# A change to a kernel

A Trainium2 kernel in Tile for eight cores. Each change is traced through the code before it is run; then its result is given, and at the end why.

## The inputs

From the reference program:

~~~python
kernel_name = 'mk_seq_preln_d1_jaxref_r4_37a244'
_drawn_inputs = setup_float32
def setup_float32(seed: int=0):
    np.random.seed(seed)
    _w = jnp.asarray
    def _L0_attn_setup():
        import jax, jax.numpy as jnp
        import numpy as np
        EPS = 1e-06
        def _feature_map(x):
            return jax.nn.elu(x) + 1.0
        key = jax.random.key(0)
        ks = jax.random.split(key, 4)
        B, L, C = (4, 2048, 256)
        s = 1.0 / np.sqrt(C)
        x = jax.random.normal(ks[0], (B, L, C), dtype=jnp.float32)
        Wq = jax.random.normal(ks[1], (C, C), dtype=jnp.float32) * s
        Wk = jax.random.normal(ks[2], (C, C), dtype=jnp.float32) * s
        Wv = jax.random.normal(ks[3], (C, C), dtype=jnp.float32) * s
        bq = jnp.zeros((C,), jnp.float32)
        bk = jnp.zeros((C,), jnp.float32)
        bv = jnp.zeros((C,), jnp.float32)
        return {'x': x, 'Wq': Wq, 'bq': bq, 'Wk': Wk, 'bk': bk, 'Wv': Wv, 'bv': bv}
    _L0_attn_in = _L0_attn_setup()
    def _L0_ffn_setup():
        import jax, jax.numpy as jnp
        import numpy as np
        D_MODEL = 256
        NUM_EXPERTS = 8
        HIDDEN = 1024
        TOP_K = 2
        key = jax.random.key(0)
        ks = jax.random.split(key, 6)
        x = jax.random.normal(ks[0], (2, 256, D_MODEL), dtype=jnp.float32)
        gate_w = jax.random.normal(ks[1], (NUM_EXPERTS, D_MODEL), dtype=jnp.float32) * (1.0 / np.sqrt(D_MODEL))
        w1 = jax.random.normal(ks[2], (NUM_EXPERTS, HIDDEN, D_MODEL), dtype=jnp.float32) * (1.0 / np.sqrt(D_MODEL))
        b1 = jax.random.normal(ks[3], (NUM_EXPERTS, HIDDEN), dtype=jnp.float32) * 0.01
        w2 = jax.random.normal(ks[4], (NUM_EXPERTS, D_MODEL, HIDDEN), dtype=jnp.float32) * (1.0 / np.sqrt(HIDDEN))
        b2 = jax.random.normal(ks[5], (NUM_EXPERTS, D_MODEL), dtype=jnp.float32) * 0.01
        return {'x': x, 'gate_w': gate_w, 'w1': w1, 'b1': b1, 'w2': w2, 'b2': b2}
    _L0_ffn_in = _L0_ffn_setup()
    _d = {'L0_attn_x': _L0_attn_in['x'], 'L0_attn_Wq': _L0_attn_in['Wq'], 'L0_attn_bq': _L0_attn_in['bq'], 'L0_attn_Wk': _L0_attn_in['Wk'], 'L0_attn_bk': _L0_attn_in['bk'], 'L0_attn_Wv': _L0_attn_in['Wv'], 'L0_attn_bv': _L0_attn_in['bv'], 'L0_ffn_gate_w': _L0_ffn_in['gate_w'], 'L0_ffn_w1': _L0_ffn_in['w1'], 'L0_ffn_b1': _L0_ffn_in['b1'], 'L0_ffn_w2': _L0_ffn_in['w2'], 'L0_ffn_b2': _L0_ffn_in['b2']}
    _x0 = _d['L0_attn_x']
    _d['L0_attn_x'] = jax.random.normal(jax.random.fold_in(jax.random.key(0), 1), (1, 4096, 256), dtype=_x0.dtype)
    del _x0
    return _d
def setup_float32(seed=0):
    import zlib
    import numpy as np
    out = dict(_drawn_inputs(seed))
    spreads = {'L0_attn_bq': (0.0, 0.8), 'L0_attn_bk': (0.0, 0.8), 'L0_attn_bv': (0.0, 0.1)}
    factors = {'L0_attn_Wq': 2.801, 'L0_ffn_b1': 8.0, 'L0_ffn_b2': 8.0}
    for name, (base, spread) in spreads.items():
        noise = np.random.default_rng([zlib.crc32(name.encode()), seed]).standard_normal(out[name].shape)
        drawn = base * np.exp(spread * noise) if base else spread * noise
        out[name] = jnp.asarray(drawn.astype(out[name].dtype))
    for name, factor in factors.items():
        out[name] = (out[name] * factor).astype(out[name].dtype)
    return out
def setup_inputs():
    return {k: jnp.asarray(v).astype(jnp.bfloat16) for k, v in setup_float32(0).items()}
~~~

## The kernel

This version passes the check below.

~~~python
import ml_dtypes
import numpy as np
from concourse import mybir
import concourse.bass as bass
from concourse.libnrt import PhysicalAddress, get_dma_mask_from_physical, logical_to_physical_core_id
BF = mybir.dt.bfloat16
F16 = mybir.dt.float16
F32 = mybir.dt.float32
I32 = mybir.dt.int32
U32 = mybir.dt.uint32
ACT = mybir.ActivationFunctionType
ALU = mybir.AluOpType
ET = mybir.EngineType
AX = mybir.AxisListType
G8 = [list(range(8))]
NE = 8
def input_shard_spec():
    c = ("core_a", "core_b", "hbm")
    return {
        "L0_attn_x": (None, c, None),
        "L0_ffn_w1": (c, None, None),
        "L0_ffn_b1": (c, None),
        "L0_ffn_w2": (c, None, None),
    }
def kernel(tc, ins, outs):
    nc = tc.nc
    x = ins["L0_attn_x"]
    out = outs[0]
    with (
        tc.sbuf_pool(name="cst", bufs=1) as cp,
        tc.sbuf_pool(name="ovl", bufs=1) as op,
        tc.psum_pool(name="gen", bufs=6) as gp,
        tc.psum_pool(name="acc", bufs=1) as qp,
    ):
        def bank(dt=F32):
            t = gp.tile([128, 512 if dt == F32 else 1024], dt, name="bank", tag="bank")
            return t
        top = [0]
        def early(name, shape, dt):
            n = 4 if dt == F32 else 2
            for d in shape[1:]:
                n *= d
            t = op.tile(shape, dt, name=name, offset=top[0])
            top[0] += (n + 31) // 32 * 32
            assert top[0] <= 32768
            return t
        RB = 65536
        RC = RB + 16384
        manual = tc.manual_schedule()
        manual.__enter__()
        xs = early("xs", [128, 4, 256], BF)
        wkv = early("wkv", [128, 2, 512], BF)
        w1s = op.tile([128, 8, 256], BF, name="w1s", offset=RB)
        wq = early("wq", [128, 2, 256], BF)
        rows = cp.tile([32, 128], BF, name="rows")
        b1r = early("b1r", [128, 1024], BF)
        w2s = op.tile([128, 2, 1024], BF, name="w2s", offset=RB + 4096)
        bkv = cp.tile([128, 512], BF, name="bkv")
        bqr = cp.tile([128, 256], BF, name="bqr")
        two = cp.tile([128, 128], BF, name="two")
        ones = cp.tile([128, 128], BF, name="ones")
        nc.vector.memset(ones[:], 1.0)
        nc.vector.memset(bkv[:], 0.0)
        nc.vector.memset(bkv[0:2, 0:256], 1.0)
        nc.vector.memset(b1r[:].bitcast(F32), 0.0)
        nc.gpsimd.memset(bqr[:], 0.0)
        nc.gpsimd.memset(bqr[0:2, :], 1.0)
        nc.vector.memset(two[:], 0.0)
        nc.vector.memset(two[0:2, :], 1.0)
        xv = x[0].rearrange("(p i) d -> p i d", p=128)
        w1v = ins["L0_ffn_w1"][0].rearrange("(n p) d -> p n d", p=128)
        for i in range(4):
            (nc.scalar if i == 3 else nc.sync).dma_start(out=xs[:, i, :], in_=xv[:, i, :])
        nc.scalar.preload_act_table_set("natural_log_exp_and_others")
        nc.scalar.dma_start(out=bkv[0:1, 0:256], in_=ins["L0_attn_bk"][:].unsqueeze(0))
        nc.scalar.dma_start(out=bkv[0:1, 256:512], in_=ins["L0_attn_bv"][:].unsqueeze(0))
        nc.sync.dma_start(out=wkv[:, :, 0:256], in_=ins["L0_attn_Wk"].rearrange("(k p) c -> p k c", p=128))
        nc.sync.dma_start(out=wkv[:, :, 256:512], in_=ins["L0_attn_Wv"].rearrange("(k p) c -> p k c", p=128))
        nc.sync.dma_start(out=w1s[:, 0:1, :], in_=w1v[:, 0:1, :])
        nc.sync.dma_start(out=b1r[0:1, :], in_=ins["L0_ffn_b1"][:, :])
        nc.sync.dma_start(out=w2s[:], in_=ins["L0_ffn_w2"][0].rearrange("(m p) h -> p m h", p=128))
        nc.sync.dma_start(out=wq[:], in_=ins["L0_attn_Wq"].rearrange("(k p) c -> p k c", p=128))
        nc.sync.dma_start(out=bqr[0:1, :], in_=ins["L0_attn_bq"][:].unsqueeze(0))
        nc.sync.dma_start(out=w1s[:, 1:8, :], in_=w1v[:, 1:8, :])
        nc.sync.dma_start(out=rows[16:32, :], in_=ins["L0_ffn_gate_w"].rearrange("e (j p) -> (e j) p", p=128))
        nc.sync.dma_start(out=rows[0:16, :], in_=ins["L0_ffn_b2"].rearrange("e (j p) -> (e j) p", p=128))
        one = ones[:]
        eps = cp.tile([128, 1], F32, name="eps")
        nc.vector.memset(eps[:], 1e-5)
        neg1 = cp.tile([128, 1], F32, name="neg1")
        nc.vector.memset(neg1[:], -1.0)
        dif = cp.tile([128, 128], F32, name="dif")
        nc.gpsimd.iota(dif[:], [[1, 128]], base=0, channel_multiplier=-1, allow_small_or_imprecise_dtypes=True)
        ident = cp.tile([128, 128], BF, name="ident")
        nc.vector.tensor_scalar(out=ident[:], in0=dif[:], scalar1=0.0, scalar2=None, op0=ALU.is_equal)
        nident = early("nident", [128, 128], BF)
        nc.vector.tensor_scalar(out=nident[:], in0=ident[:], scalar1=-1.0, scalar2=None, op0=ALU.mult)
        last = early("last", [128, 128], BF)
        nc.vector.memset(last[:], 0.0)
        nc.vector.memset(last[0:1, 127:128], 1.0)
        xn2 = [cp.tile([128, 256], BF, name=f"xn2_{i}") for i in range(4)]
        vaug = early("vaug", [128, 4, 8, 33], BF)
        epr = cp.tile([128, 8], BF, name="epr")
        hi = float(np.asarray(1e-6 / 128, dtype=ml_dtypes.bfloat16))
        nc.gpsimd.memset(epr[0:64, :], hi)
        nc.gpsimd.memset(epr[64:128, :], (1e-6 - 64 * hi) / 64)
        hdif = cp.tile([128, 4], F32, name="hdif")
        nc.gpsimd.iota(hdif[:], [[-32, 4]], base=0, channel_multiplier=1, allow_small_or_imprecise_dtypes=True)
        iota8 = cp.tile([128, 8], F32, name="iota8")
        nc.gpsimd.iota(iota8[:], [[1, 8]], base=0, channel_multiplier=0, allow_small_or_imprecise_dtypes=True)
        iota1 = cp.tile([128, 512], F16, name="iota1")
        nc.gpsimd.iota(iota1[:], [[1, 512]], base=1, channel_multiplier=0, allow_small_or_imprecise_dtypes=True)
        sid = cp.tile([128, 8], F32, name="sid")
        nc.gpsimd.iota(sid[:], [[128, 8]], base=0, channel_multiplier=1, allow_small_or_imprecise_dtypes=True)
        pm = [op.tile([128, 4, 512], BF, name=f"pm{e}", offset=32768 + 4096 * e) for e in range(NE)]
        def clear(*es):
            for e in es:
                nc.gpsimd.memset(pm[e][:].rearrange("p i c -> p (i c)").bitcast(F32), 0.0)
        clear(0, 1, 2, 3)
        pmx = cp.tile([128, 4, 1536], BF, name="pmx")
        cum = cp.tile([128, 9], F32, name="cum")
        nc.gpsimd.memset(cum[:, 0:1], 0.0)
        zer = cp.tile([128, 8], F32, name="zer")
        wte = cp.tile([128, 4, 10], BF, name="wte")
        nc.gpsimd.iota(wte[:, :, 8], [[0, 4]], base=1, channel_multiplier=1, allow_small_or_imprecise_dtypes=True)
        nc.gpsimd.iota(wte[:, :, 9], [[128, 4]], base=0, channel_multiplier=0, allow_small_or_imprecise_dtypes=True)
        nc.gpsimd.memset(zer[:], 0.0)
        for i in range(4):
            nc.gpsimd.memset(xn2[i][:, 255:256], 1.0)
        ypsum = [qp.tile([128, 512], F32, name=f"ypsum{m}") for m in range(2)]
        wide = ones[:].unsqueeze(1).to_broadcast([128, 4, 128])
        for u in range(7):
            nc.tensor.matmul(ypsum[u % 2][:].rearrange("p (a c) -> p a c", a=4), lhsT=one, rhs=wide, start=True, stop=True)
        def rstd(out, tmp, var):
            nc.scalar.activation(out=tmp, in_=var, func=ACT.Ln, bias=eps[:])
            nc.scalar.activation(out=out, in_=tmp, func=ACT.Exp, scale=-0.5)
        st = cp.tile([128, 4, 6], F32, name="st")
        mv = cp.tile([128, 4, 2], F32, name="mv")
        lnv = cp.tile([128, 4], F32, name="lnv")
        rs = cp.tile([128, 4], F32, name="rs")
        xn = early("xn", [128, 4, 256], BF)
        xnt = early("xnt", [128, 2, 512], BF)
        tbs = [bank(BF) for _ in range(2)]
        kps = [bank() for _ in range(2)]
        vps = [bank() for _ in range(2)]
        sqx = cp.tile([128, 256], F32, name="sqx")
        sx = cp.tile([128, 2], F32, name="sx")
        mx2 = cp.tile([128, 1], F32, name="mx2")
        for c, f in enumerate((ACT.Copy, ACT.Square)):
            nc.scalar.activation(out=sqx[:], in_=xs[:, 3, :], func=f, accum_out=sx[:, c:c + 1])
        for i in range(2):
            nc.vector.bn_stats(out=st[:, i, :], in_=xs[:, i, :])
        for i in range(2):
            nc.vector.bn_aggr(out=mv[:, i, :], in_=st[:, i, :])
        nc.vector.scalar_tensor_tensor(out=mx2[:], in0=sx[:, 0:1], scalar=1.0 / 65536.0, in1=sx[:, 0:1], op0=ALU.mult, op1=ALU.mult)
        nc.vector.bn_stats(out=st[:, 2, :], in_=xs[:, 2, :])
        nc.vector.scalar_tensor_tensor(out=mv[:, 3, 1:2], in0=sx[:, 1:2], scalar=1.0 / 256.0, in1=mx2[:], op0=ALU.mult, op1=ALU.subtract)
        nc.vector.bn_aggr(out=mv[:, 2, :], in_=st[:, 2, :])
        nc.vector.tensor_scalar(out=mv[:, 3, 0:1], in0=sx[:, 0:1], scalar1=1.0 / 256.0, scalar2=None, op0=ALU.mult)
        pieces = [(0, 1), (1, 2), (2, 4), (4, 6), (6, 8)]
        w1o = [op.tile([128, 2, hi - lo, 128], BF, name=f"w1o{lo}", offset=RB + 8192 + 512 * lo) for lo, hi in pieces]
        w2o = op.tile([128, 2048], BF, name="w2o", offset=RB + 12288)
        rstd(rs[:, 0:2], lnv[:, 0:2], mv[:, 0:2, 1])
        def bias(ts, b, c):
            nc.tensor.matmul(ts[b][:].rearrange("p (i c) -> p i c", i=2), lhsT=two[:], rhs=bkv[:, c:c + 256].unsqueeze(1).to_broadcast([128, 2, 256]), start=True, stop=False, skip_group_check=True)
        def project(ts, b, c):
            for u in range(2):
                for k in range(2):
                    nc.tensor.matmul(ts[b][:, u * 256:(u + 1) * 256], lhsT=xnt[:, k, b * 256 + u * 128:b * 256 + (u + 1) * 128], rhs=wkv[:, k, c:c + 256], start=False, stop=(k == 1), skip_group_check=True)
        def fold(ps, lo, n):
            v = ps.rearrange("p (k j t) -> p k j t", k=2, j=n)
            for j in range(n):
                nc.tensor.matmul(v[:, :, j, :], lhsT=w1s[:, lo + j, 255:256].to_broadcast([128, 128]), rhs=nident[:].unsqueeze(1).to_broadcast([128, 2, 128]), start=True, stop=False, skip_group_check=True)
                for k in range(2):
                    nc.tensor.matmul(v[:, k, j, :], lhsT=w1s[:, lo + j, k * 128:(k + 1) * 128], rhs=ident[:], start=False, stop=(k == 0), skip_group_check=True)
                nc.tensor.matmul(v[:, 1, j, :], lhsT=last[:], rhs=b1r[:, (lo + j) * 128:(lo + j + 1) * 128], start=False, stop=True, skip_group_check=True)
        def turn_xn(b):
            for u in range(2):
                for k in range(2):
                    nc.tensor.transpose(tbs[b][:, k * 256 + u * 128:k * 256 + u * 128 + 128], xn[:, 2 * b + u, k * 128:(k + 1) * 128], ident[:])
        bias(kps, 0, 0)
        bias(kps, 1, 0)
        rstd(rs[:, 2:4], lnv[:, 2:4], mv[:, 2:4, 1])
        ex = [early(f"ex{b}", [128, 512], BF) for b in range(2)]
        kf = early("kf", [128, 4, 256], BF)
        for i in range(4):
            nc.vector.tensor_scalar(out=xn[:, i, :], in0=xs[:, i, :], scalar1=mv[:, i, 0:1], scalar2=rs[:, i:i + 1], op0=ALU.subtract, op1=ALU.mult)
        for k in range(2):
            nc.tensor.transpose(tbs[0][:, k * 128:(k + 1) * 128], xn[:, 0, k * 128:(k + 1) * 128], ident[:])
        for k in range(2):
            nc.tensor.matmul(ypsum[1][:, k * 128:(k + 1) * 128], lhsT=xn[:, 1, k * 128:(k + 1) * 128], rhs=ident[:], start=True, stop=True)
        bias(vps, 0, 256)
        turn_xn(1)
        for u, src in enumerate((tbs[0], ypsum[1])):
            nc.scalar.activation(out=xnt[:, :, u * 128:(u + 1) * 128], in_=src[:, 0:256].rearrange("p (k t) -> p k t", k=2), func=ACT.Copy)
        nc.vector.tensor_copy(out=xnt[:, :, 256:512], in_=tbs[1][:, 0:512].rearrange("p (k t) -> p k t", k=2))
        project(kps, 0, 0)
        bias(vps, 1, 256)
        project(kps, 1, 0)
        upper = cp.tile([128, 128], BF, name="upper")
        nc.vector.tensor_scalar(out=upper[:], in0=dif[:], scalar1=0.0, scalar2=None, op0=ALU.is_gt)
        nc.vector.memset(vaug[:, :, :, 32:33], 1.0)
        hge = cp.tile([128, 4], F32, name="hge")
        nc.vector.tensor_scalar(out=hge[:], in0=hdif[:], scalar1=0.0, scalar2=None, op0=ALU.is_ge)
        hmask = cp.tile([128, 4], F32, name="hmask")
        nc.vector.scalar_tensor_tensor(out=hmask[:], in0=hdif[:], scalar=32.0, in1=hge[:], op0=ALU.is_lt, op1=ALU.mult)
        kvg = early("kvg", [128, 8, 66], F32)
        w1g = [cp.tile([128, 8, 256 * (hi - lo)], BF, name=f"w1g{lo}") for lo, hi in pieces]
        w2g = [cp.tile([128, 8, 512], BF, name=f"w2g{b}") for b in range(4)]
        coll = tc.collective(replica_groups=G8, shared_outs=[kvg[:], *[w[:] for w in w1g + w2g]], sems=10)
        cc = coll.__enter__()
        incs = {}
        def send(n, dst, src):
            incs[n] = (cc.sems[n], cc.remote_dma_broadcast_einops(dst, src, remote_sem=cc.sems[n], repeat="R p f -> S p R f"), dst)
        def recv(n):
            sem, inc, dst = incs[n]
            cc.wait_inc(sem, inc, acquire=[dst])
        fold(ypsum[0][:, 0:256], 0, 1)
        for b in range(2):
            project(vps, b, 256)
        for b in range(2):
            nc.scalar.activation(out=ex[b][:], in_=kps[b][:], func=ACT.Exp, bias=neg1[:])
            nc.vector.scalar_tensor_tensor(out=kf[:, 2 * b:2 * b + 2, :].rearrange("p i c -> p (i c)"), in0=ex[b][:], scalar=1.0, in1=kps[b][:], op0=ALU.min, op1=ALU.max)
            if b == 0:
                nc.vector.tensor_copy(out=w1o[0][:].rearrange("p k j t -> p (k j t)"), in_=ypsum[0][:, 0:256])
        send(1, w1g[0][:], w1o[0][:].rearrange("p k j t -> p (k j t)"))
        clear(4, 5)
        for b in range(2):
            nc.scalar.activation(out=vaug[:, 2 * b:2 * b + 2, :, 0:32], in_=vps[b][:].rearrange("p (i h c) -> p i h c", i=2, h=8), func=ACT.Copy)
        qf = [early(f"qf{h}", [128, 512], BF) for h in range(2)]
        exq = [early(f"exq{hh}", [128, 512], BF) for hh in range(2)]
        qps = []
        def query(hh):
            ps = bank()
            qps.append(ps)
            nc.tensor.matmul(ps[:].rearrange("p (a c) -> p a c", a=4), lhsT=bqr[:, hh * 128:(hh + 1) * 128], rhs=wide, start=True, stop=False)
            for k in range(2):
                nc.tensor.matmul(ps[:], lhsT=wq[:, k, hh * 128:(hh + 1) * 128], rhs=xnt[:, k, :], start=False, stop=(k == 1))
            nc.scalar.activation(out=exq[hh][:], in_=ps[:], func=ACT.Exp, bias=neg1[:])
        query(0)
        kvp = ypsum[1]
        for i in range(4):
            for hh in range(2):
                nc.tensor.matmul(kvp[:, hh * 256:hh * 256 + 132], lhsT=kf[:, i, hh * 128:(hh + 1) * 128], rhs=vaug[:, i, 4 * hh:4 * hh + 4, :].rearrange("p h c -> p (h c)"), start=(i == 0 and hh == 0), stop=(i == 3), skip_group_check=True)
        query(1)
        kvc = cp.tile([128, 2, 33], F32, name="kvc")
        kvv = kvp[:].rearrange("p (h c) -> p h c", h=2)
        for b in range(4):
            nc.vector.tensor_copy(out=kvc[32 * b:32 * b + 32, :, :], in_=kvv[32 * b:32 * b + 32, :, 33 * b:33 * b + 33])
        send(0, kvg[:], kvc[:].rearrange("p h c -> p (h c)"))
        def turn_w1(q, copy):
            lo, hi = pieces[q]
            n = hi - lo
            ps = bank()
            fold(ps[:, 0:256 * n], lo, n)
            flat = w1o[q][:].rearrange("p k j t -> p (k j t)")
            copy(flat, ps[:, 0:256 * n])
            return lambda: send(1 + q, w1g[q][:], flat)
        def act_copy(out, in_):
            nc.scalar.activation(out=out, in_=in_, func=ACT.Copy)
        def dve_copy(out, in_):
            nc.vector.tensor_copy(out=out, in_=in_)
        nc.vector.scalar_tensor_tensor(out=qf[0][:], in0=exq[0][:], scalar=1.0, in1=qps[0][:], op0=ALU.min, op1=ALU.max)
        rps = bank(BF)
        nc.tensor.transpose(rps[:, 0:32], rows[:], ident[0:32, 0:32])
        smf = cp.tile([128, 16], F32, name="smf")
        gt = cp.tile([128, 2, 8], BF, name="gt")
        nc.vector.tensor_copy(out=gt[:], in_=rps[:, 16:32].rearrange("p (e k) -> p k e", k=2))
        turn_w1(1, act_copy)()
        nc.scalar.activation(out=smf[:], in_=rps[:, 0:16], func=ACT.Copy)
        turn_w1(2, act_copy)()
        nc.vector.scalar_tensor_tensor(out=qf[1][:], in0=exq[1][:], scalar=1.0, in1=qps[1][:], op0=ALU.min, op1=ALU.max)
        sgp = bank()
        for k in range(2):
            nc.tensor.matmul(sgp[:, 0:8], lhsT=one, rhs=gt[:, k, :], start=(k == 0), stop=(k == 1))
        sgn = cp.tile([128, 8], F32, name="sgn")
        gc = cp.tile([128, 2, 8], F32, name="gc")
        gs = cp.tile([128, 2, 2, 8], BF, name="gs")
        nc.scalar.activation(out=sgn[:], in_=sgp[:, 0:8], func=ACT.Copy, scale=-1.0 / 256.0)
        turn_w1(3, act_copy)()
        nc.gpsimd.tensor_tensor(out=gc[:], in0=gt[:], in1=sgn[:].unsqueeze(1).to_broadcast([128, 2, 8]), op=ALU.add)
        nc.gpsimd.tensor_copy(out=gs[:, 0, :, :], in_=gc[:])
        nc.gpsimd.tensor_tensor(out=gs[:, 1, :, :], in0=gc[:], in1=gs[:, 0, :, :], op=ALU.subtract)
        def turn_w2(q, n):
            ps = bank(BF)
            for j in range(n):
                for m in range(2):
                    c = j * 256 + m * 128
                    nc.tensor.transpose(ps[:, c:c + 128], w2s[:, m, (2 * q + j) * 128:(2 * q + j + 1) * 128], ident[:])
            return ps[:, 0:256 * n]
        tb = bank(BF)
        for i in range(4):
            for k in range(2):
                nc.tensor.transpose(tb[:, k * 512 + i * 128:k * 512 + i * 128 + 128], xs[:, i, k * 128:(k + 1) * 128], ident[:])
        xt = early("xt", [128, 2, 512], BF)
        act_copy(xt[:].rearrange("p k t -> p (k t)"), tb[:])
        aps = [bank() for _ in range(4)]
        for ps in aps:
            nc.tensor.matmul(ps[:, 0:264].rearrange("p (h c) -> p h c", c=33)[:, :, 32], lhsT=one, rhs=epr[:], start=True, stop=False, skip_group_check=True)
        recv(0)
        gps = ypsum
        kvs = cp.tile([128, 66], F32, name="kvs")
        nc.vector.tensor_reduce(out=kvs[:], in_=kvg[:].rearrange("p r c -> p c r"), axis=AX.X, op=ALU.add)
        bd = cp.tile([128, 2, 4, 33], BF, name="bd")
        nc.vector.tensor_tensor(
            out=bd[:],
            in0=kvs[:].rearrange("p (h c) -> p h c", h=2).unsqueeze(2).to_broadcast([128, 2, 4, 33]),
            in1=hmask[:].unsqueeze(1).unsqueeze(3).to_broadcast([128, 2, 4, 33]),
            op=ALU.mult,
        )
        attn = early("attn", [128, 4, 256], BF)
        x1 = cp.tile([128, 4, 256], F32, name="x1")
        rden = cp.tile([128, 4, 8], F32, name="rden")
        at = early("at", [128, 2, 512], BF)
        st2 = cp.tile([128, 4, 6], F32, name="st2")
        mv2 = cp.tile([128, 4, 2], F32, name="mv2")
        mx = cp.tile([128, 4, 8], F32, name="mx")
        ix = cp.tile([128, 4, 8], U32, name="ix")
        def attend(i):
            for hh in range(2):
                nc.tensor.matmul(aps[i][:, hh * 132:(hh + 1) * 132], lhsT=qf[hh][:, i * 128:(i + 1) * 128], rhs=bd[:, hh, :, :].rearrange("p b c -> p (b c)"), start=False, stop=True, skip_group_check=True)
        sums = cp.tile([128, 2, 2], F32, name="sums")
        def invert(i):
            den = aps[i][:, 0:264].rearrange("p (h c) -> p h c", c=33)[:, :, 32]
            if i < 2:
                nc.vector.reciprocal(out=rden[:, i, :], in_=den)
            else:
                nc.scalar.activation(out=rden[:, i, :], in_=den, func=ACT.Ln)
        def normal(i):
            pv = aps[i][:, 0:264].rearrange("p (h c) -> p h c", c=33)
            nc.vector.tensor_tensor(out=attn[:, i, :].rearrange("p (h c) -> p h c", c=32), in0=pv[:, :, 0:32], in1=rden[:, i, :].unsqueeze(2).to_broadcast([128, 8, 32]), op=ALU.mult)
            if i == 3:
                nc.vector.bn_stats(out=st2[:, 0, :], in_=x1[:, 0, :])
            eng = nc.vector if i == 3 else nc.gpsimd
            if i == 3:
                eng.scalar_tensor_tensor(out=x1[:, i, :], in0=xs[:, i, :], scalar=1.0, in1=attn[:, i, :], op0=ALU.mult, op1=ALU.add, accum_out=sums[:, 0, i - 2:i - 1])
            else:
                eng.tensor_tensor(out=x1[:, i, :], in0=xs[:, i, :], in1=attn[:, i, :], op=ALU.add)
        def stats2(i):
            nc.vector.bn_stats(out=st2[:, i, :], in_=x1[:, i, :])
            nc.vector.bn_aggr(out=mv2[:, i, :], in_=st2[:, i, :])
        sq = cp.tile([128, 256], F32, name="sq")
        m2 = cp.tile([128, 2], F32, name="m2")
        def sums2(i):
            if i == 2:
                nc.scalar.activation(out=sq[:], in_=x1[:, i, :], func=ACT.Copy, accum_out=sums[:, 0, i - 2:i - 1])
            nc.scalar.activation(out=sq[:], in_=x1[:, i, :], func=ACT.Square, accum_out=sums[:, 1, i - 2:i - 1])
        def gate(i):
            tb = bank(BF)
            for k in range(2):
                nc.tensor.transpose(tb[:, k * 128:k * 128 + 128], attn[:, i, k * 128:(k + 1) * 128], ident[:])
            nc.scalar.activation(out=at[:, :, i * 128:(i + 1) * 128], in_=tb[:, 0:256].rearrange("p (k t) -> p k t", k=2), func=ACT.Copy)
        def gate1(i):
            for k in range(2):
                for c in range(2):
                    nc.tensor.matmul(gps[i // 2][:, (i % 2) * 8:(i % 2) * 8 + 8], lhsT=at[:, k, i * 128:(i + 1) * 128], rhs=gs[:, c, k, :], start=False, stop=(k == 1 and c == 1), skip_group_check=True)
        def top2(b):
            for u in range(2):
                nc.vector.max(out=mx[:, 2 * b + u, :], in_=gps[b][:, u * 8:(u + 1) * 8])
            for u in range(2):
                nc.vector.max_index(out=ix[:, 2 * b + u, :], in_max=mx[:, 2 * b + u, :], in_values=gps[b][:, u * 8:(u + 1) * 8])
        for i in range(4):
            attend(i)
        def gate0():
            for i in range(4):
                for k in range(2):
                    for c in range(2):
                        nc.tensor.matmul(gps[i // 2][:, (i % 2) * 8:(i % 2 + 1) * 8], lhsT=xt[:, k, i * 128:(i + 1) * 128], rhs=gs[:, c, k, :], start=(i % 2 == 0 and k == 0 and c == 0), stop=False, skip_group_check=True)
        scratch = bank()
        def fill(n):
            for _ in range(n):
                nc.tensor.matmul(scratch[:].rearrange("p (a c) -> p a c", a=4), lhsT=one, rhs=wide, start=True, stop=True)
        for i in range(4):
            invert(i)
        nc.scalar.activation(out=rden[:, 2:4, :], in_=rden[:, 2:4, :], func=ACT.Exp, scale=-1.0)
        for i in range(4):
            normal(i)
        clear(6, 7)
        nc.gpsimd.memset(pmx[:, 0:2, 0:1024].bitcast(F32), 0.0)
        gate0()
        gate(0)
        gate(1)
        gate(2)
        gate1(0)
        gate(3)
        gate1(1)
        fill(1)
        gate1(2)
        gate1(3)
        sums2(3)
        sums2(2)
        nc.vector.bn_aggr(out=mv2[:, 0, :], in_=st2[:, 0, :])
        top2(0)
        top2(1)
        sel = cp.tile([128, 4, 2, 8], BF, name="sel")
        nc.vector.tensor_tensor(out=sel[:], in0=iota8[:].unsqueeze(1).unsqueeze(1).to_broadcast([128, 4, 2, 8]), in1=ix[:, :, 0:2].unsqueeze(3).to_broadcast([128, 4, 2, 8]), op=ALU.is_equal)
        ss = cp.tile([128, 4, 8], BF, name="ss")
        nc.vector.tensor_tensor(out=ss[:], in0=sel[:, :, 0, :], in1=sel[:, :, 1, :], op=ALU.add)
        turn_w1(4, act_copy)()
        rk = bank()
        for u in range(2):
            nc.tensor.matmul(rk[:, 0:32].rearrange("p (i e) -> p i e", e=8), lhsT=upper[:], rhs=sel[:, :, u, :], start=(u == 0), stop=False, skip_group_check=True)
        for i in range(4):
            hi = 8 - i
            for u in range(2):
                nc.tensor.matmul(rk[:, (i + 1) * 8:hi * 8].rearrange("p (i e) -> p i e", e=8), lhsT=one, rhs=sel[:, i:i + 1, u, :].to_broadcast([128, hi - 1 - i, 8]), start=False, stop=(i == 3 and u == 1), skip_group_check=True)
        t1 = turn_w2(0, 4)
        t2 = turn_w2(2, 4)
        scratch = bank()
        fill(2)
        rsel = cp.tile([128, 4, 8], F32, name="rsel")
        nc.vector.bn_stats(out=st2[:, 1, :], in_=x1[:, 1, :])
        nc.vector.scalar_tensor_tensor(out=rsel[:], in0=rk[:, 0:32].rearrange("p (i e) -> p i e", e=8), scalar=1.0, in1=ss[:], op0=ALU.add, op1=ALU.mult)
        nc.vector.bn_aggr(out=mv2[:, 1, :], in_=st2[:, 1, :])
        dl = cp.tile([128, 4], F32, name="dl")
        lnv2 = cp.tile([128, 4], F32, name="lnv2")
        rs2 = cp.tile([128, 4], F32, name="rs2")
        nc.vector.scalar_tensor_tensor(out=m2[:], in0=sums[:, 0, :], scalar=1.0 / 65536.0, in1=sums[:, 0, :], op0=ALU.mult, op1=ALU.mult)
        nc.vector.tensor_scalar(out=mv2[:, 2:4, 0], in0=sums[:, 0, :], scalar1=1.0 / 256.0, scalar2=None, op0=ALU.mult)
        nc.vector.scalar_tensor_tensor(out=mv2[:, 2:4, 1], in0=sums[:, 1, :], scalar=1.0 / 256.0, in1=m2[:], op0=ALU.mult, op1=ALU.subtract)
        nc.vector.tensor_tensor_scan(out=cum[:, 1:9], data0=rk[:, 32:40], data1=zer[:], initial=0.0, op0=ALU.add, op1=ALU.add)
        cnt = cp.tile([128, 40], I32, name="cnt")
        nc.vector.tensor_scalar(out=cnt[:, 0:32], in0=rk[:, 32:64], scalar1=1.0, scalar2=None, op0=ALU.max)
        nc.vector.tensor_copy(out=cnt[:, 32:40], in_=cum[:, 0:8])
        rstd(rs2[:], lnv2[:], mv2[:, :, 1])
        nmr = cp.tile([128, 4], F32, name="nmr")
        dls = cp.tile([128, 4], F32, name="dls")
        e21 = cp.tile([128, 4], F32, name="e21")
        def onehot0(i):
            w = 128 * (i + 1)
            nc.vector.tensor_scalar(out=pm[0][:, i, 0:w], in0=iota1[:, 0:w], scalar1=rsel[:, i, 0:1], scalar2=None, op0=ALU.is_equal)
        onehot0(0)
        onehot0(1)
        nc.vector.scalar_tensor_tensor(out=nmr[:], in0=mv2[:, :, 0], scalar=-1.0, in1=rs2[:], op0=ALU.mult, op1=ALU.mult)
        for i in range(2):
            nc.scalar.activation(out=xn2[i][:, 0:255], in_=x1[:, i, 0:255], func=ACT.Identity, bias=nmr[:, i:i + 1], scale=rs2[:, i:i + 1])
        act_copy(w2o[:, 0:512], t1[:, 0:512])
        onehot0(2)
        onehot0(3)
        for i in (2, 3):
            nc.vector.tensor_scalar(out=xn2[i][:, 0:255], in0=x1[:, i, 0:255], scalar1=mv2[:, i, 0:1], scalar2=rs2[:, i:i + 1], op0=ALU.subtract, op1=ALU.mult)
        engs = (ET.PE, ET.Activation, ET.DVE)
        eng = {ET.PE: nc.tensor, ET.Activation: nc.scalar, ET.DVE: nc.vector}
        why = "counts are sums of 512 zeros and ones"
        sr = {}
        _, ns = nc.values_load_multi_w_load_instructions(cnt[0:1, 0:24], engines=engs, min_val=1, max_val=512, skip_runtime_bounds_check_because=why)
        for en in engs:
            for g in range(2 if en == ET.Activation else 4):
                for e in range(4 * g, 4 * g + 4):
                    sr[en, e] = eng[en].shape_register(e)
                eng[en].move_shape([sr[en, e] for e in range(4 * g, 4 * g + 4)], [[(1, ns[e + 8 * (e > 7)])] for e in range(4 * g, 4 * g + 4)])
        _, offr = nc.values_load_multi_w_load_instructions(cnt[0:1, 32:40], engines=(ET.Activation, ET.DVE, ET.Pool), min_val=0, max_val=1024, skip_runtime_bounds_check_because=why)
        def pe(ap, e):
            return ap.shape_from_register(sr[ET.PE, e])
        def ac(ap, e):
            return ap.shape_from_register(sr[ET.Activation, e])
        def dv(ap, e):
            return ap.shape_from_register(sr[ET.DVE, e])
        for q in range(5):
            recv(1 + q)
        def onehot(e):
            for i in range(4 if e else 0):
                u = e if i > 1 else 8 + e
                nc.vector.tensor_scalar(out=dv(pm[e][:, i, :], u), in0=dv(iota1[:], u), scalar1=rsel[:, i, e:e + 1], scalar2=None, op0=ALU.is_equal)
            nc.gpsimd.tensor_copy(out=pmx[:, 0:2, bass.ds(offr[e], 256)], in_=pm[e][:, 0:2, 0:256])
            nc.gpsimd.tensor_copy(out=pmx[:, 2:4, bass.ds(offr[e], 512)], in_=pm[e][:, 2:4, :])
        xg = cp.tile([128, 2, NE, 512], BF, name="xg")
        hs = [op.tile([128, 8, 512], BF, name=f"h{e}", offset=8192 * e if e < 6 else RC + 8192 * (e - 6)) for e in range(NE)]
        def gather(e):
            for m in range(2):
                ps = ypsum[m]
                for i, u in ((3, e), (2, 24 + e), (1, 8 + e), (0, 16 + e)) if e > 1 else ((2, e), (3, e), (1, 8 + e), (0, 8 + e)):
                    nc.tensor.matmul(pe(ps[:], u), lhsT=xn2[i][:, m * 128:(m + 1) * 128], rhs=pe(pm[e][:, i, :], u), start=(i == (3 if e > 1 else 2)), stop=(i == 0), skip_group_check=True)
                nc.scalar.activation(out=ac(xg[:, m, e, :], e), in_=ac(ps[:], e), func=ACT.Copy)
        def levels(*us):
            for u in us:
                sr[ET.PE, u] = nc.tensor.shape_register(u)
            nc.tensor.move_shape([sr[ET.PE, u] for u in us], [[(1, ns1[u - 16] if u < 24 else ns[u - 16])] for u in us])
        def layer1(e):
            h = hs[e]
            for j in range(8):
                if j == 3 and e == 0:
                    gather(1)
                    levels(18, 19, 20, 21)
                if j == 6 and e == 0:
                    gather(2)
                if (e, j) in ((1, 2), (2, 2)):
                    q = e + 1
                    act_copy(w2o[:, q * 512:(q + 1) * 512], t2[:, (q % 2) * 512:(q % 2 + 1) * 512])
                    send(6 + q, w2g[q][:], w2o[:, q * 512:(q + 1) * 512])
                ps = bank()
                for k in range(2):
                    q = (0, 1, 2, 2, 3, 3, 4, 4)[j]
                    lo, hi = pieces[q]
                    c = (k * (hi - lo) + j - lo) * 128
                    nc.tensor.matmul(pe(ps[:], e), lhsT=w1g[q][:, e, c:c + 128], rhs=pe(xg[:, k, e, :], e), start=(k == 0), stop=(k == 1))
                if j in ((0, 1, 3, 5, 7) if e < 6 else (0, 2, 4, 6)):
                    nc.scalar.activation(out=ac(h[:, j, :], e), in_=ac(ps[:], e), func=ACT.Relu)
                else:
                    nc.vector.tensor_scalar(out=dv(h[:, j, :], e), in0=dv(ps[:], e), scalar1=0.0, scalar2=None, op0=ALU.max)
        wt = cp.tile([128, 4, 2], F32, name="wt")
        dn = cp.tile([128, 4], F32, name="dn")
        wa = cp.tile([128, 2, 4, 8], F32, name="wa")
        ge = cp.tile([128, 2, 8, 8], F32, name="ge")
        own = cp.tile([128, 8, 8], F32, name="own")
        def weigh():
            nc.vector.tensor_tensor(out=dl[:], in0=mx[:, :, 1], in1=mx[:, :, 0], op=ALU.subtract)
            nc.vector.tensor_tensor(out=dls[:], in0=dl[:], in1=rs2[:], op=ALU.mult)
            nc.scalar.activation(out=e21[:], in_=dls[:], func=ACT.Exp)
            for c in range(2):
                nc.vector.tensor_tensor(out=ge[:, c, :, :], in0=sid[:].unsqueeze(2).to_broadcast([128, 8, 8]), in1=cum[:, c:c + 8].unsqueeze(1).to_broadcast([128, 8, 8]), op=ALU.is_ge)
        def weigh2():
            nc.vector.tensor_scalar(out=dn[:], in0=e21[:], scalar1=1.0, scalar2=None, op0=ALU.add)
            nc.vector.reciprocal(out=wt[:, :, 0], in_=dn[:])
            nc.vector.tensor_tensor(out=wt[:, :, 1], in0=e21[:], in1=wt[:, :, 0], op=ALU.mult)
        def weigh3():
            for c in range(2):
                nc.vector.tensor_tensor(out=wa[:, c, :, :], in0=sel[:, :, c, :], in1=wt[:, :, c:c + 1].to_broadcast([128, 4, 8]), op=ALU.mult)
            nc.vector.tensor_tensor(out=wte[:, :, 0:8], in0=wa[:, 0, :, :], in1=wa[:, 1, :, :], op=ALU.add)
            nc.vector.tensor_tensor(out=own[:], in0=ge[:, 0, :, :], in1=ge[:, 1, :, :], op=ALU.subtract)
        onehot(0)
        levels(26, 27, 28, 29)
        levels(30, 31)
        gather(0)
        _, ns1 = nc.values_load_multi_w_load_instructions(cnt[0:1, 24:32], engines=(ET.PE,), min_val=1, max_val=512, skip_runtime_bounds_check_because=why)
        send(6, w2g[0][:], w2o[:, 0:512])
        onehot(1)
        dve_copy(w2o[:, 512:1024], t1[:, 512:1024])
        send(7, w2g[1][:], w2o[:, 512:1024])
        for e in range(NE):
            if e + 2 < NE:
                onehot(e + 2)
            layer1(e)
            if e in (1, 2, 3):
                (weigh, weigh2, weigh3)[e - 1]()
            if 2 < e + 2 < NE:
                gather(e + 2)
            if e == 0:
                levels(22, 23)
        for q in range(6, 9):
            recv(q)
        ys = [op.tile([128, 1536], BF, name=f"ys{m}", offset=RB + 8192 + 3072 * m) for m in range(2)]
        pwt = op.tile([128, 8, 512], BF, name="pwt", offset=RB)
        wsl = cp.tile([128, 8], F32, name="wsl")
        tid = cp.tile([128, 8], F32, name="tid")
        wsm = cp.tile([128, 8, 8], F32, name="wsm")
        yb = [ypsum, [bank(), bank()]]
        nc.scalar.activation(out=yb[1][0][:].rearrange("p (a c) -> p a c", a=4), in_=wide, func=ACT.Copy)
        nc.vector.memset(yb[1][1][:], 0.0)
        groups = [(0, 1, 4), (0, 4, 8), (1, 1, 8), (2, 1, 8), (3, 1, 8)]
        every = [op.tile([128, hi - lo, 256], BF, name=f"every{g}", offset=8192 * (i + 1) + 512 * (lo - 1)) for g, (i, lo, hi) in enumerate(groups)]
        wps = bank()
        order = [1, 2, 3, 4, 5, 6, 7, 0]
        def second(n, m, j):
            e = order[n]
            b = j // 2
            c = (j % 2) * 256 + m * 128
            nc.tensor.matmul(pe(yb[n % 2][m][:], e), lhsT=w2g[b][:, e, c:c + 128], rhs=pe(hs[e][:, j, :], e), start=(j == 0), stop=(j == 7))
        for j0, j1 in ((0, 6), (6, 8)):
            for m in range(2):
                for j in range(j0, j1):
                    second(0, m, j)
            if not j0:
                for j in range(6):
                    second(1, 0, j)
                recv(9)
                coll.__exit__(None, None, None)
        for n, e in enumerate(order):
            for m in range(2):
                for j in range(8 if n == 0 else 6 if n == 1 and m == 0 else 0, 8):
                    second(n, m, j)
                    js = range(4 * j - 24, 4 * j - 20) if n == 1 and m == 0 else (j,)
                    for u in js if n in (1, 2) else ():
                        t, i = divmod((n - 1) * 16 + m * 8 + u, 4)
                        nc.tensor.matmul(wps[:, t * 10:t * 10 + 10], lhsT=pmx[:, i, t * 128:(t + 1) * 128], rhs=wte[:, i, :], start=(t == 0 and i == 0), stop=(i == 3), skip_group_check=True)
                b = smf[:, e * 2 + m:e * 2 + m + 1]
                dst = ys[m][:, bass.ds(offr[e], 512)] if e else dv(ys[m][:, 0:512], 0)
                src = yb[n % 2][m][:] if e else dv(yb[n % 2][m][:], 0)
                if m == 0 or n in (3, 4):
                    if not e:
                        dst, src = ac(ys[m][:, 0:512], 0), ac(yb[n % 2][m][:], 0)
                    nc.scalar.activation(out=dst, in_=src, func=ACT.Identity, bias=b)
                else:
                    nc.vector.tensor_scalar(out=dst, in0=src, scalar1=b, scalar2=None, op0=ALU.add)
            if n == 2:
                pw = wps[:, 0:80].rearrange("p (s e) -> p s e", e=10)
                nc.vector.tensor_reduce(out=tid[:], in_=pw[:, :, 8:10], axis=AX.X, op=ALU.add)
                nc.vector.tensor_tensor(out=wsm[:], in0=pw[:, :, 0:8], in1=own[:], op=ALU.mult)
                nc.vector.tensor_reduce(out=wsl[:], in_=wsm[:], axis=AX.X, op=ALU.add)
            for q in {2: (6, 7, 0, 1), 3: (2, 3), 4: (4, 5)}.get(n, ()):
                (nc.gpsimd if q > 5 else nc.vector).tensor_scalar(out=pwt[:, q, :], in0=iota1[:], scalar1=tid[:, q:q + 1], scalar2=wsl[:, q:q + 1], op0=ALU.is_equal, op1=ALU.mult)
        yn = op.tile([128, 2, 8, 128], BF, name="yn", offset=40960)
        for g in (1, 0):
            for m in range(2):
                ps = bank(BF)
                for u in range(4):
                    nc.tensor.transpose(ps[:, u * 128:(u + 1) * 128], ys[m][:, (4 * g + u) * 128:(4 * g + u + 1) * 128], ident[:])
                (dve_copy if m == g else act_copy)(yn[:, m, 4 * g:4 * g + 4, :], ps[:, 0:512].rearrange("p (s t) -> p s t", s=4))
        slots = (4, 5, 6, 7, 0, 1, 2, 3)
        res = [cp.tile([128, 256], BF, name=f"res{i}") for i in range(4)]
        for m in range(2):
            for s in slots:
                nc.tensor.matmul(ypsum[m][:, 0:128], lhsT=pwt[:, s, 0:128], rhs=yn[:, m, s, :], start=(s == 4), stop=(s == 3))
            nc.vector.tensor_tensor(out=res[0][:, m * 128:(m + 1) * 128], in0=x1[:, 0, m * 128:(m + 1) * 128], in1=ypsum[m][:, 0:128], op=ALU.add)
        ob = [None] + [bank() for _ in range(3)]
        for i in range(1, 4):
            for s in slots:
                nc.tensor.matmul(ob[i][:, 0:256].rearrange("p (m d) -> p m d", m=2), lhsT=pwt[:, s, i * 128:(i + 1) * 128], rhs=yn[:, :, s, :], start=(s == 4), stop=(s == 3))
            nc.vector.tensor_tensor(out=res[i][:], in0=x1[:, i, :], in1=ob[i][:, 0:256], op=ALU.add)
        manual.__exit__(None, None, None)
        def home(arm):
            lg, node = arm.logical, arm.node_id_4
            to = logical_to_physical_core_id(lg - lg % 8, node, trn_type="TRN2")
            return lg % 8, PhysicalAddress.from_phys(to, node_id=node), to
        def mask(lg, node):
            a = logical_to_physical_core_id(lg, node, trn_type="TRN2")
            b = logical_to_physical_core_id(lg - lg % 8, node, trn_type="TRN2")
            return get_dma_mask_from_physical(a, b)
        with tc.collective(replica_groups=G8, shared_outs=[w[:] for w in every], sems=len(groups)) as cc:
            ov = out[0].rearrange("(r p i) d -> p r i d", r=8, p=128)
            for arm in tc.SwitchCoreId([ET.Pool, ET.SP], n=512):
                r, pa, to = home(arm)
                if r:
                    for g, (i, lo, hi) in enumerate(groups):
                        if lo <= r < hi:
                            cc.remote_dma(every[g][:, r - lo, :], res[i][:], remote_sem=cc.sems[g], pid=pa.pnc, routing_id=pa.rid, dma_engine_mask=mask(arm.logical, arm.node_id_4))
                else:
                    cc.wait_entry_barrier(synchronizes=[w[:] for w in every])
                    for g, (i, lo, hi) in enumerate(groups):
                        total = sum(mask(arm.logical + q, arm.node_id_4).bit_count() for q in range(lo, hi))
                        cc.wait_inc(cc.sems[g], total, acquire=[every[g][:]])
                    nc.sync.dma_start(out=ov[:, 0, 0, :], in_=res[0][:])
                    nc.sync.dma_start(out=ov[:, 0, 1, :], in_=res[1][:])
                    for g, (i, lo, hi) in enumerate(groups):
                        nc.sync.dma_start(out=ov[:, lo:hi, i, :], in_=every[g][:])
                        if 0 < g < 3:
                            nc.sync.dma_start(out=ov[:, 0, g + 1, :], in_=res[g + 1][:])
~~~

## The check

Each version is built for the chip and then run in the instruction-level simulator with its race detector on. The run must end, and the outputs must be finite and agree with the reference within bounds. A version can fail by a data race, a semaphore race, a deadlock, NaN or inf, wrong values, a read of memory that it has not written, or a refusal by the build. The simulator fills memory that was never written with NaN and refuses most reads of bytes that still belong to an earlier tile. Tile gives a tile its slot at its first write; tiles of one tag take their slots in the order in which the code first writes them, while other ready work may be reordered; a deadlock over slots is found when the kernel is built.

## Change 1, to the kernel above

~~~diff
--- before.py
+++ after.py
@@ -561,13 +561,14 @@
                 for j in range(j0, j1):
                     second(0, m, j)
             if not j0:
-                for j in range(6):
-                    second(1, 0, j)
+                for m in range(2):
+                    for j in range(6):
+                        second(1, m, j)
                 recv(9)
                 coll.__exit__(None, None, None)
         for n, e in enumerate(order):
             for m in range(2):
-                for j in range(8 if n == 0 else 6 if n == 1 and m == 0 else 0, 8):
+                for j in range((8, 6, 0)[min(n, 2)], 8):
                     second(n, m, j)
                     js = range(4 * j - 24, 4 * j - 20) if n == 1 and m == 0 else (j,)
                     for u in js if n in (1, 2) else ():
~~~

### Trace

1. The diff, in order.
 - Hunk line 1: after the first `second(0, m, j)` pass (j 0..5), the prefetch for n=1 grows from `m=0` only to `for m in range(2)`, j 0..5. It touches PSUM tiles `yb[1][0]` and `yb[1][1]`, `w2g[0..2]`, `hs[2]`.
 - Hunk line 2: the main loop's j range becomes `(8, 6, 0)[min(n, 2)]`, so at n=1 both m start at j=6. The loop body also holds the `wps` matmuls, indexed through `js`.

2. Can the six moved matmuls run where they now stand? They read `w2g[b][:, e, c:c+128]` with b = j//2 = 0, 1, 2. `recv(6)`, `recv(7)`, `recv(8)` stand before them in the text, and `w2g[3]` (sem 9) is touched only from j=6, after `recv(9)`. Column c = (j%2)*256+128 at most 384, ending at 512, inside the tile. `hs[order[1]]` is `hs[2]`, written by `layer1(2)` earlier. These reads are covered.

3. Is the destination `yb[1][1]` ready? It is `bank()`, first written by `nc.vector.memset(yb[1][1][:], 0.0)`, which precedes the first prefetch. The j=0 matmul carries start, j=1..5 accumulate, and j=6, 7 come in the main loop. Between j=5 and j=6 the PE writes other tiles: `second(0, ...)` into `ypsum`, and `wps`, plus `yb[1][0]`. The Trainium skill (PSUM page) says a starting matmul clears bits over its own 2 KiB bank and written quadrants only. Each of these tiles is a separate bank, so the open group in `yb[1][1]` keeps its bits. The accumulation order 0..7 is complete. This place closes.

4. Slots of tag "bank": six. `yb[1]` takes two and `wps` one. The change adds no tile and no new first write; `wps` is still first written at n=1, m=0, j=6. No cycle over slots arises here. The wait on semaphore 9 follows the prefetch and its sends were issued in `layer1(2)`; nothing the sends need comes from the prefetch.

5. Main loop, n=0: `range(8, 8)` is empty, same as before, and the evacuations of `ypsum[0]`, `ypsum[1]` follow j=7 from the (6, 8) pass. n=2 and above: `range(0, 8)`, as before.

6. What else does the n=1 trip carry? The line `js = range(4 * j - 24, 4 * j - 20) if n == 1 and m == 0 else (j,)` emits the slot-weight matmuls, with `t, i = divmod((n - 1) * 16 + m * 8 + u, 4)`.
 - n=1, m=0: j=6 gives u 0..3, j=7 gives u 4..7. Indices 0..7, so t=0 and t=1 with i 0..3 each.
 - n=1, m=1: `js` is `(j,)`. Formerly j 0..7 gave indices 8..15. Now j is 6 and 7 only: index 14 is (t=3, i=2), index 15 is (t=3, i=3).
 - n=2: m=0 gives 16..23, m=1 gives 24..31, so t=4..7 in full.
 Indices 8..13 are never issued: t=2 for all i, and t=3 for i=0, 1.

7. Does anything else write `wps[:, 20:30]`, the t=2 columns? `wps = bank()` has no memset; the only writer is the matmul to `wps[:, t * 10:t * 10 + 10]`. The start flag on t=0, i=0 clears bits over the bank, not data, so columns 20..29 keep whatever the slot held. The tag has been recycled many times, e.g. by `layer1`'s `ps = bank()`, so those bytes belong to an earlier tile.

8. Who reads them? At n=2, `pw = wps[:, 0:80]` viewed as [128, 8, 10]; `nc.vector.tensor_reduce(out=tid[:], in_=pw[:, :, 8:10], ...)` reads columns 28 and 29 for s=2. The next `tensor_tensor` on `pw[:, :, 0:8]` reads 20..27. Neither is guarded. The first read meets bytes that this `wps` tile never received, on every schedule.

9. Columns 30..39 (t=3) get i=2 first, with the bit clear, so it overwrites, then i=3 adds. They are written but hold half the token sum; that alone would give wrong `tid` and weights for slots 384..511 holding tokens with i=0 or 1. It is a second, later consequence.

10. Weighing: the added matmuls are sound in operands and waits. The shortened j range drops six `wps` matmuls, leaving t=2 unwritten. The read at `tid` is certain and comes before any value reaches an output, so a refused read of unwritten or stale PSUM bytes is the expected first failure, ahead of wrong values.

Verdict before the run: it reads memory that it has not written, or goes out of bounds (chance of passing: 2 in 100).

### Result

The version read memory that it had not written, or went out of bounds.

~~~text
concourse.bass_interp.WorkerFailure: Worker process crashed during simulation: 1 (exit code 1), 2 (exit code 1), 3 (exit code 1), 4 (exit code 1), 5 (exit code 1), 6 (exit code 1), 7 (exit code 1)
Worker 1 raised RuntimeError: Attempt to read data for psum tensor bank_1152 (id: 97) accessed memory that's potentially conflicting with
- bank_1118 (line 36, id: 91)
(The other workers' errors are in this exception's `raised`, and on stderr.)
~~~

## Trying a fix

Steps 6 to 8 found it. The message fits: bank_1152 (id 97) is likely `wps`, and bank_1118 (id 91) the slot's earlier tile, both made at line 36. The repair must issue indices 8 to 15 in the two remaining trips of n=1, m=1.

~~~diff
--- before.py
+++ after.py
@@ -571,5 +571,5 @@
                 for j in range((8, 6, 0)[min(n, 2)], 8):
                     second(n, m, j)
-                    js = range(4 * j - 24, 4 * j - 20) if n == 1 and m == 0 else (j,)
+                    js = range(4 * j - 24, 4 * j - 20) if n == 1 else (j,)
                     for u in js if n in (1, 2) else ():
                         t, i = divmod((n - 1) * 16 + m * 8 + u, 4)
~~~

At n=1 both m now give u 0 to 3 at j=6 and 4 to 7 at j=7, so indices 0 to 15 are issued once each, in order, and n=2 adds 16 to 31. All 80 columns are written before the reductions. The start flag stays on the first matmul alone. No tile, send or semaphore count is added; the early group in `yb[1][1]` follows its memset and the waits for `w2g[0]` to `w2g[2]`. Little risk remains. Chance of passing: 95 in 100.

The patched version passed the check.

The pass confirms that the restored `wps` matmuls remove the refused read and that the outputs then agree with the reference; the patched version was not run on a chip. It cures the fault with no added ordering, and the longer prefetch stays whole. The reading of `bank_1152` as `wps` was marked likely, and the one-line patch bears it out.

## Why change 1 failed

The rule that decides the case is that bytes of a reused slot which the new tile has not written still belong to an earlier tile, and the simulator refuses most reads of them, the `tensor_reduce` into `tid` included. It comes from the check's text. Before the change m=1 ran j from 0 to 7 at n=1, so every index was issued.

A chip would be harmed: by the code, `tid` and `wsl` for slot group 2 would come from leftover data, and group 3 would lack two of its four terms.

The trace in hindsight. The verdict before the run was right, and steps 6 to 8 decided it. The second fault of step 9, the incomplete t=3 sum, is absent from the patched version, which issues all eight indices at m=1. That version also keeps the longer prefetch into `yb[1][1]`, so its pass agrees, for the check, with what steps 2 to 4 found about operands, open groups and slots.

To carry over. When a loop's range is shortened because part of its body was moved ahead, list every other statement in the body that takes its index from that loop and recount the indices it still issues against what the later reads cover.
